# A change to a kernel

A Trainium2 kernel in raw Bass. Each change is traced through the code before it is run; then its result is given, and at the end why.

## The inputs

From the reference program:

~~~python
kernel_name = 'mk_adaln_d2_jaxref_r8_339e1a'
~~~

The reference program's inputs, by name, type and shape:

~~~text
L0_attn_x: float32 [2, 1024, 128]
L0_attn_W_in: float32 [512, 128]
L0_attn_conv_w: float32 [256, 4]
L0_attn_conv_b: float32 [256]
L0_attn_W_x: float32 [96, 256]
L0_attn_W_dt: float32 [256, 64]
L0_attn_b_dt: float32 [256]
L0_attn_A_log: float32 [256, 16]
L0_attn_D_param: float32 [256]
L0_attn_W_out: float32 [128, 256]
L0_ffn_router_w: float32 [8, 128]
L0_ffn_w1: float32 [8, 512, 128]
L0_ffn_b1: float32 [8, 512]
L0_ffn_w2: float32 [8, 128, 512]
L0_ffn_b2: float32 [8, 128]
L0_c: float32 [2, 128]
L0_wmod: float32 [128, 768]
L1_attn_rms_weight: float32 [128]
L1_attn_w_A: float32 [128, 128]
L1_attn_b_A: float32 [128]
L1_attn_w_x: float32 [128, 128]
L1_attn_w_sidegate: float32 [128, 128]
L1_attn_w_output: float32 [128, 128]
L1_attn_w_o: float32 [128, 128]
L1_ffn_router_w: float32 [16, 128]
L1_ffn_router_bias: float32 [16]
L1_ffn_bank_mag: float32 [16, 128, 256]
L1_ffn_bank_freq: float32 [16, 128, 256]
L1_ffn_bank_phase: float32 [16, 256]
L1_ffn_bank_down: float32 [16, 256, 128]
L1_ffn_norm_w: float32 [128]
L1_c: float32 [2, 128]
L1_wmod: float32 [128, 768]
~~~

## The kernel

This version passes the check below. Parts that the changes do not touch are left out, as marked.

~~~python
from contextlib import ExitStack
import concourse.bass as bass
from concourse import mybir
F32 = mybir.dt.float32
BF16 = mybir.dt.bfloat16
I32 = mybir.dt.int32
ALU = mybir.AluOpType
ACT = mybir.ActivationFunctionType
AX = mybir.AxisListType.X
P = 128
BATCH = 2
T = 2048
NTILE = T // P
CHUNK = 512
NCHUNK = T // CHUNK
CT = CHUNK // P
SEQ = T // BATCH
C = 128
# ... lines 19 to 22 left out
PAD = TAPS - 1
R = 64
E0, F0 = 8, 512
E1, H1 = 16, 256
FK0, FK1 = F0 // P, H1 // P
ST0 = (2 * T + E0 * (P - 1)) // P
ST1 = (2 * T + E1 * (P - 1)) // P
XR = 8
AHEAD0 = 13
PACK = (8, 6)
# ... lines 33 to 39 stand in the diff
NPAIR = (ST1 + 1) // 2
QG = 3
QP = 2 * QG
QUARTERS = NG // QG
MR = 3
LN_EPS = 1e-5
RMS_EPS1 = 1e-5
RMS_EPS2 = 1e-6
BIG = 64.0
# ... lines 49 to 52 left out
PI = 3.141592653589793
# ... lines 54 to 57 left out
XT1, PA, PX, PS, PG, BK1, XT2, SQ1 = range(8)
# ... lines 59 to 61 left out
RANK1 = (PA, PX)
TABLE = (PS, XT2)
# ... lines 64 to 67 left out
TAB = 96
# ... lines 69 to 78 left out
K, NCONST = columns([("ident", P), ("tri", P), ("sel", NS), ("eiota", E1), ("jiota", ST1),
                     ("reset", E1 * NTILE)])
def adaln_two_layers(nc, x, consts, vecs, w_in, conv_rows, w_x, w_dt, w_out, w1, b1, w2, b2, wmod,
                     w4, wo, mf, phase, down, norm_w, rbias1, out):
    h_dram = nc.dram_tensor("h_dram", (T + 1, C), F32, kind="Internal").ap()
    x_slots = nc.dram_tensor("x_slots", (E1 * XS, C), F32, kind="Internal").ap()
    y_dram = [nc.dram_tensor(f"y_dram{l}", (2 * T + n * P, C), F32, kind="Internal").ap()
              for l, n in enumerate((ST0, ST1))]
# ... lines 87 to 90 left out
    with ctx:
        start_at = 16512
        top = [start_at]
        def place(name, shape, dt=F32, at=None):
# ... lines 95 to 98 left out
            end = begin + (size + 31) // 32 * 32
            if at is None:
                top[0] = end
            assert end <= 229344, (name, end)
            return nc.alloc_sbuf_tensor_at(name, shape, dt, offset=begin), end
# ... lines 104 to 111 left out
        hT = put("hT", [P, BATCH, PAD + SEQ])
# ... lines 113 to 133 left out
        rows_i = put("rows_i", [P, 2, ST1], I32)
# ... lines 135 to 137 left out
        p_next = put("p_next", [P, 1])
        spare = put("spare", [P, ST1])
        NPACK = [(n + w - 1) // w for n, w in zip((ST0, ST1), PACK)]
# ... lines 141 to 146 left out
        zero_s, e = place("zero_s", [P, C], at=sc_at)
        ones_c, e = place("ones_c", [P, P], at=e)
        diag_g, e = place("diag_g", [P, BATCH, P], at=e)
        modT = put("modT", [P, BATCH, 4])
# ... lines 151 to 161 left out
        xcmp = put("xcmp", [P, (ST1 + 1) * E1])
# ... lines 163 to 167 left out
        aT, e = place("aT", [P, T], at=f0_at)
        bT, e = place("bT", [P, T], at=e)
        sideT, e = place("sideT", [P, T], at=e)
        gateT, e = place("gateT", [P, T], at=e)
        scanT, e = place("scanT", [P, T], at=e)
# ... lines 173 to 175 left out
        freq, e = place("freq", [P, ST1, H1], at=f0_at)
# ... lines 177 to 225 left out
        j_rows, e = place("j_rows", [P, 2, 2 * ST1, NTILE], BF16, at=e)
        j_hot, e = place("j_hot", [P, 2, ST1, NTILE], BF16, at=e)
        p_rep, e = place("p_rep", [P, P, NTILE], BF16, at=e)
        j_rep, e = place("j_rep", [P, ST1, NTILE], BF16, at=e)
# ... lines 230 to 235 left out
        picked, e = place("picked", [P, ST1], at=e)
        rows_f, e = place("rows_f", [P, 2, ST1], at=e)
# ... lines 238 to 244 left out
        count_i, e = place("count_i", [P, E1 // 2], I32, at=e)
# ... lines 246 to 258 left out
        def bank(b, n=1):
            return ps[:, b, :] if n == 1 else ps[:, b:b + n, :]
        def chunk_of(buf, c):
            at = PAD + c % 2 * CHUNK
            return buf[:, c // 2, at:at + CHUNK]
        def decay_of(g, d):
            return bank(DECAY[(2 * g + d) % 3])
# ... lines 266 to 276 left out
        def z_bank(c, d):
            return FRONT if c else (FRONT, BACK)[d]
        ident = cst[:, K["ident"]]
        conv_b, b_dt, d_skip = vec[:, V["convb"]], vec[:, V["bdt"]], vec[:, V["dskip"]]
        names = ("in_small in_x in_wmod in_ssm in_w1 in_b1 in_l1 in_nw in_down zeros_set h_saved mod_silu mod_ps mod_done "
 "consts_b ln_stats ln_rstd h_ready hT_ps hT_sb conv_ps z_ps xc_ready zs_ready dbl_ps dtlow_sb "
 "dt_ps dt_taken softp_done dt_ready bcf_ready b_rows_saved z_raw xc_raw c_ps a_ready bu_ready scan_done prod_ready prod_pool "
 "sum_done y_ready o_ps x_added logit_ps logit_sb neg_ready pad_zeroed "
 "mask_ready rank_ps pick_exp pick_exp_done tiles_ready j_hot_ready p_hot_ready hi_ready lo_ready table_ps rows_ready "
# ... lines 286 to 292 stand in the diff
        b_loaded = [sem(f"b_loaded{u}") for u in range(BRING)]
        c_loaded = [sem(f"c_loaded{u}") for u in range(CRING)]
        saved = [sem(f"rows_out{u}") for u in range(XR)]
        w1_loaded = [sem(f"w1_loaded{u}") for u in range(WR)]
        def rounds(l, u):
            return l * len(range(u, ST0, XR))
        w1_rounds = [len(range(u, ST0, WR)) for u in range(WR)]
        def experts(engine, l):
            n, w = (E0, E1)[l], PACK[l]
            packs = [engine.value_load(pack_i[TAB:TAB + 1, l, g:g + 1], min_val=0, max_val=n ** w - 1) for g in range(NPACK[l])]
            return lambda j: packs[j // w] // n ** (j % w) % n
        def pair(p):
            return range(2 * p, min(2 * p + 2, ST1))
# ... lines 306 to 309 left out
        def group(g):
            return slice(GT * g, min(GT * (g + 1), ST1))
# ... lines 312 to 316 left out
        def _(sp):
# ... lines 318 to 339 left out
            sp.dma_start(h_dram[0:1, :], zero_s[0:1, :]).then_inc(S["h_saved"], 16)
# ... lines 341 to 363 left out
            for j in range(ST0):
# ... lines 365 to 367 left out
                sp.dma_start(w1r[:, j % WR, :], w1[:, bass.ds(e, 1), :].rearrange("p a f -> p (a f)")).then_inc(w1_loaded[j % WR], 16)
# ... lines 369 to 374 left out
            def load_rows(l, n, c, y):
                if c == 0:
                    for u in range(XR):
                        sp.wait_ge(saved[u], 16 * (rounds(l, u) + len(range(u, n, XR))))
                for k in range(2):
                    at = k * T + c * CHUNK
                    rows = y_dram[l][at:at + CHUNK, :].rearrange("(t p) c -> p t c", p=P)
                    sp.dma_start(y[k][:, c * CT:(c + 1) * CT, :], rows).then_inc(gathered[c], 16)
            for c in range(NCHUNK):
# ... lines 384 to 393 stand in the diff
                if p >= MR:
                    sp.wait_ge(S["mag_ps1"], p - MR + 1)
                for j in pair(p):
                    e = expert1(j)
                    sp.dma_start(mfr[:, j % (2 * MR), :], mf_s[:, bass.ds(e, 1), :].rearrange("p a f -> p (a f)")).then_inc(w1_loaded[p % MR], 16)
            def load_slots(p):
                if p >= SLOT_RINGS:
                    sp.wait_ge(S["xt_ps1"], 2 * (p - SLOT_RINGS) + 4)
                done, _ = slots_loaded(p)
                for j in pair(p):
                    row = expert1(j) * XS + inners[j // PACK[1]] // E1 ** (j % PACK[1]) % E1 * P
                    sp.dma_start(xl1[:, j % (2 * XR), :], x_slots[bass.ds(row, P), :]).then_inc(done, 16)
            for p in range(MR):
                load_weights(p)
            sp.wait_ge(S["spread"], 16 * PICKS)
            sp.wait_ge(S["padded"], 16 * E1)
# ... lines 410 to 416 left out
            for c in range(NCHUNK):
                load_rows(1, ST1, c, y1)
            for c in range(NCHUNK):
                sp.wait_ge(S["o_final"], c + 1)
                sp.dma_start(out_rows[:, c * CT:(c + 1) * CT, :], x_tok[:, c * CT:(c + 1) * CT, :]).then_inc(S["stored"], 16)
            sp.wait_ge(S["stored"], 16 * NCHUNK)
        @block.gpsimd
        def _(pool):
            chain = [0]
            def then(ins):
                chain[0] += 1
                ins.then_inc(S["pool_chain"], 1)
                pool.wait_ge(S["pool_chain"], chain[0])
            def take_rows(j):
# ... lines 431 to 435 left out
                pool.indirect_dma_start(xl0[:, j % (2 * XR), :], None, h_dram,
                                        bass.IndirectOffsetOnAxis(ap=rows_i[:, 0, j:j + 1], axis=0)).then_inc(loaded[u], 16)
            def put_rows(l, j, ys, slots, copied):
# ... lines 439 to 442 left out
                pool.indirect_dma_start(y_dram[l], bass.IndirectOffsetOnAxis(ap=rows_i[:, 1, j:j + 1], axis=0),
# ... lines 444 to 447 left out
            for l, n in enumerate((E0, E1)):
                for i in range(PACK[l]):
                    pool.memset(pack_w[:, l, i:i + 1], float(n ** i))
# ... lines 451 to 457 left out
            pool.memset(zero_s[:, :], 0.0).then_inc(S["zeros_set"], 1)
            pool.memset(hT[:, :, 0:PAD], 0.0).then_inc(S["pad_zeroed"], 1)
# ... lines 460 to 497 left out
            for j in range(ST0):
                put_rows(0, j, ys0, XR, j + 3)
                if j + AHEAD0 < ST0:
# ... lines 501 to 520 left out
            def spread_rows(c, k):
                pool.wait_ge(S["slots_ready"], c + 1)
                pool.wait_ge(S["rows1"], c + 1)
                for t in range(c * CT, (c + 1) * CT):
                    pool.indirect_dma_start(x_slots, bass.IndirectOffsetOnAxis(ap=slot_i[:, k, t:t + 1], axis=0),
                                            h_tok[:, t, :], None).then_inc(S["spread"], 16)
# ... lines 527 to 536 left out
            for j in range(ST1):
                put_rows(1, j, ys1, 2 * XR, j // 2 + 1)
        @block.scalar
        def _(act):
            chain = [0]
            def then(ins):
                chain[0] += 1
                ins.then_inc(S["act_chain"], 1)
                act.wait_ge(S["act_chain"], chain[0])
            LOG_EXP, SILU_TANH_SIN, SIGMOID = "natural_log_exp_and_others", "silu_and_others", "sigmoid_and_others"
            def rstd(s, c):
                act.wait_ge(S["ln_stats"], s * NCHUNK + c + 1)
                if s == 0:
                    then(nc.scalar.activation(ln_rs[:, c, :], ln_m2[:, c, :], ACT.Ln, bias=vec_eps(LN_EPS), scale=1.0 / C))
                else:
                    then(nc.scalar.activation(ln_rs[:, c, :], ln_mv[:, c, :, 1], ACT.Ln, bias=vec_eps(LN_EPS)))
                nc.scalar.activation(ln_rs[:, c, :], ln_rs[:, c, :], ACT.Exp, scale=-0.5).then_inc(S["ln_rstd"], 1)
# ... lines 554 to 562 left out
            def columns_first(c):
                act.wait_ge(S["hT_ps"], c + 1)
                act.wait_ge(S["pad_zeroed"], 1)
                nc.scalar.activation(chunk_of(hT, c), bank(TP), ACT.Copy).then_inc(S["hT_sb"], 1)
            def z_copy(c, d):
# ... lines 568 to 570 left out
                nc.scalar.activation(zsT[:, c % 2, d, :], bank(z_bank(c, d)), ACT.Copy).then_inc(S["z_raw"], 1)
            def conv_copy(c, d):
                act.wait_ge(S["conv_ps"], 2 * c + d + 1)
                nc.scalar.activation(xcT[:, c % 2, d, :], bank(conv_bank(c, d)), ACT.Identity,
                                     bias=conv_b[:, d:d + 1]).then_inc(S["xc_raw"], 1)
# ... lines 576 to 584 left out
            def low_and_rows(c):
# ... lines 586 to 589 left out
                nc.scalar.activation(dtlow[:, :], ps[0:R, b, :], ACT.Copy).then_inc(S["dtlow_sb"], 1)
                nc.scalar.activation(bc_f[:, c % 2, :], ps[R:R + 2 * NS, b, :], ACT.Copy).then_inc(S["bcf_ready"], 1)
            def dt_parts(c, d):
# ... lines 593 to 598 left out
                nc.scalar.activation(dtT[:, c % 2, d, :], bank(b), ACT.Relu, bias=b_dt[:, d:d + 1])
                nc.scalar.activation(softp[:, d, :], bank(b), ACT.Abs, bias=b_dt[:, d:d + 1]).then_inc(S["dt_taken"], 1)
            def dt_logs(c, d):
                act.wait_ge(S["dt_taken"], 2 * c + d + 1)
                then(nc.scalar.activation(softp[:, d, :], softp[:, d, :], ACT.Exp, scale=-1.0))
                nc.scalar.activation(bank(dt_bank(d)), softp[:, d, :], ACT.Ln, bias=1.0).then_inc(S["softp_done"], 1)
            def decays(g):
# ... lines 606 to 608 left out
                for d in range(ND):
                    if 2 * g + d >= 3:
                        act.wait_ge(S["scan_done"], 2 * g + d - 2)
                    nc.scalar.activation(decay_of(g, d), dtT[:, c % 2, d, :], ACT.Exp,
                                         scale=neg_a[:, d, n:n + 1]).then_inc(S["a_ready"], 1)
            def carry_out(g):
                c, n = divmod(g, NS)
                act.wait_ge(S["scan_done"], 2 * g + 2)
                nc.scalar.activation(carry[:, :, n:n + 1], hs[:, g % RING, :, CHUNK - 1:CHUNK], ACT.Copy).then_inc(S["carried"], 1)
            def normed_rows(c):
                act.wait_ge(S["rs1"], c + 1)
                for t in range(CT):
                    ins = nc.scalar.activation(h_tok[:, c * CT + t, :], x_tok[:, c * CT + t, :], ACT.Identity,
                                               bias=ln_nmr[:, c, t:t + 1], scale=ln_rs[:, c, t:t + 1])
                ins.then_inc(S["xhat1"], 1)
            def columns_out(c):
# ... lines 625 to 628 left out
                nc.scalar.activation(hR[:, :], bank(BACK), ACT.Identity, bias=modT0[:, b, 1:2], scale=modT0[:, b, 0:1]).then_inc(S["hT_sb"], 1)
# ... lines 630 to 645 left out
            nc.scalar.activation(modT0[:, :, :], ps[:, Y_BANK, 0:BATCH * 2].rearrange("p (b k) -> p b k", k=2), ACT.Copy)
# ... lines 647 to 664 left out
                if n in after and c:
                    after[n](c - 1)
            after[8](NCHUNK - 1)
            act.wait_ge(S["modT_ps"], 2)
            nc.scalar.activation(modT[:, :, :], ps[:, C_BANK, MOD_AT:MOD_AT + BATCH * 4].rearrange("p (b k) -> p b k", k=4), ACT.Copy)
            nc.scalar.activation(phaseT[:, :, :], ps[:, C_BANK, PHASE_AT:PHASE_AT + FK1 * E1].rearrange("p (e k) -> p e k", k=FK1), ACT.Identity,
                                 bias=eps_s[:, 2:3], scale=1.0 / (2 * PI)).then_inc(S["phase_ready"], 1)
            nc.scalar.activation(b1T[:, :, :], ps[:, C_BANK, 0:FK0 * E0].rearrange("p (e k) -> p e k", k=FK0), ACT.Copy).then_inc(S["b1_ready"], 1)
            after[12](NCHUNK - 1)
# ... lines 674 to 685 stand in the diff
            def first_half(j):
                e = expert(j)
                act.wait_ge(S["up_ps0"], j + 1)
                for k in range(FK0 // 2):
                    ins = nc.scalar.activation(ht0[:, j % 2, k * P:(k + 1) * P], ps[:, 2 + j % 2, k * P:(k + 1) * P], ACT.Relu,
                                               bias=b1T[:, bass.ds(e, 1), k])
                ins.then_inc(S["first_sb0"], 1)
            act.wait_ge(S["tiles_ready"], 1)
            act.wait_ge(S["b1_ready"], 1)
# ... lines 695 to 697 left out
            for j in range(ST0):
                first_half(j)
                if j + 2 < ST0:
                    copy_xt0(j + 2)
            act.wait_ge(S["in_f1"], 16 * E1)
            nc.scalar.activation(mf_s[:, :, H1:2 * H1], mf_s[:, :, H1:2 * H1], ACT.Copy, scale=1.0 / (2 * PI)).then_inc(S["bank_scaled"], 1)
            act.preload_act_table_set(LOG_EXP)
            def normed(c, rs_done, counted, done):
                act.wait_ge(S[rs_done], counted + c + 1)
                for t in range(CT):
                    ins = nc.scalar.activation(h_tok[:, c * CT + t, :], x_tok[:, c * CT + t, :], ACT.Identity,
                                               bias=ln_nmr[:, c, t:t + 1], scale=ln_rs[:, c, t:t + 1])
                ins.then_inc(S[done], 1)
            def columns_in(c):
                b = c // 2
                act.wait_ge(S["t1_ps"], c + 1)
                act.wait_ge(S["prep_done"], 1)
                nc.scalar.activation(chunk_of(hT, c), bank(XT1), ACT.Identity, bias=modT[:, b, 1:2], scale=modT[:, b, 0:1]).then_inc(S["hT1"], 1)
                if c:
                    act.wait_ge(S["ss_ps"], c)
                nc.scalar.activation(sq1[:, :], bank(XT1), ACT.Square, bias=modT[:, b, 1:2], scale=modT[:, b, 0:1]).then_inc(S["sq1"], 1)
            def rms_columns(c):
# ... lines 720 to 737 stand in the diff
                                     ACT.Copy).then_inc(S["rows1"], 1)
            def normed_in(c):
                normed(c, "rs1", NCHUNK, "xhat1")
            def normed_out(c):
                normed(c, "rs2", 0, "xhat2")
            normed_in(0)
            columns_in(0)
            normed_in(1)
            rms_columns(0)
            columns_in(1)
            normed_in(2)
            rms_columns(1)
            columns_in(2)
            normed_in(3)
            rms_columns(2)
            columns_in(3)
            rms_columns(3)
            act.preload_act_table_set(SIGMOID)
            sigmoids(0)
            sigmoids(1)
# ... lines 758 to 764 stand in the diff
                normed_out(c)
                columns_router(c)
# ... lines 767 to 773 stand in the diff
                nc.scalar.activation(xt1[:, p % 2, 0:n], ps[:, p % 2, 0:n], ACT.Copy).then_inc(S["xt_sb1"], 1)
            def freq_abs(p):
                g, n = p // 2, len(pair(p))
                at = p % 2 * 2
                act.wait_ge(S["freq_ps1"], p + 1)
                if g >= 2:
                    act.wait_ge(S["theta1"], g - 1)
                nc.scalar.activation(fabs[:, g % 2, at:at + n, :].rearrange("p a h -> p (a h)"), ps[:, 2 + p % 2 * 2, 0:n * H1],
                                     ACT.Abs).then_inc(S["up_abs1"], 1)
            def mag_copy(p):
# ... lines 784 to 787 left out
                nc.scalar.activation(mag[:, at:at + n, :].rearrange("p a h -> p (a h)"), ps[:, 3 + p % 2 * 2, 0:n * H1],
                                     ACT.Copy).then_inc(S["mag_sb1"], 1)
            def softplus_tail(g):
                f = fabs[:, g % 2, 0:group(g).stop - group(g).start, :]
                act.wait_ge(S["up_abs1"], 2 * g + 2)
                nc.scalar.activation(f, f, ACT.Exp, scale=-2 * PI).then_inc(S["soft_e1"], 1)
                act.wait_ge(S["soft_e1"], g + 1)
                nc.scalar.activation(f, f, ACT.Ln, bias=1.0).then_inc(S["soft_l1"], 1)
            def trig(g):
# ... lines 797 to 799 left out
                nc.scalar.activation(freq[:, group(g), :], freq[:, group(g), :], ACT.Sin, scale=-TURN).then_inc(S["trig1"], 1)
# ... lines 801 to 820 left out
            def squares(c):
                act.wait_ge(S["o_mix"], c + 1)
                for t in range(c * CT, (c + 1) * CT):
                    ins = nc.scalar.activation(o1sq[:, t, :], o1[:, t, :], ACT.Square, scale=C ** -0.5, accum_out=ssum[:, t:t + 1])
                ins.then_inc(S["o_sq"], 1)
                ss = ssum[:, c * CT:(c + 1) * CT]
                act.wait_ge(S["o_sq"], c + 1)
                then(nc.scalar.activation(ss, ss, ACT.Ln, bias=vec_eps(RMS_EPS2)))
                nc.scalar.activation(ss, ss, ACT.Exp, scale=-0.5).then_inc(S["o_rstd"], 1)
            def weigh_second(c):
                act.wait_ge(gathered[c], 16 * 4)
                for t in range(c * CT, (c + 1) * CT):
                    ins = nc.scalar.activation(y1[0][:, t, :], y1[0][:, t, :], ACT.Copy, scale=wts[:, 0, t:t + 1])
# ... lines 834 to 842 left out
        def _(pe):
# ... lines 844 to 861 left out
            def table(l, st):
                b = TABLE[l]
                for k in range(2):
                    pe.wait_ge(S["hi_ready"], 2 * l + k + 1)
                    pe.wait_ge(S["lo_ready"], 2 * l + k + 1)
                    for t in range(NTILE):
                        if t % (NTILE // 2) == 0:
                            pe.wait_ge(S["p_hot_ready"], 4 * l + 2 * k + t // (NTILE // 2) + 1)
                        last = nc.tensor.matmul(ps[:, b, 0:2 * st], p_hot[:, k, :, t], j_rows[:, k, 0:2 * st, t],
# ... lines 871 to 875 left out
            for lb, (q0, q1) in enumerate(((1, 2), (3, 4), (5, 6), (7, 0))):
                w = wmod_s[:, lb // BATCH, :]
                nc.tensor.matmul(bank(q0), sc_wide[:, lb, :], w[:, 0:CHUNK], start=True, stop=True)
                nc.tensor.matmul(ps[:, q1, 0:2 * C], sc_wide[:, lb, :], w[:, CHUNK:6 * C], start=True, stop=True).then_inc(S["mod_ps"], 1)
            pe.wait_ge(S["mod_done"], 1)
            def z_half(c, d):
# ... lines 882 to 886 left out
                nc.tensor.matmul(bank(z_bank(c, d)), win_s[:, DIN + d * P:DIN + (d + 1) * P], hT[:, b, lo:lo + CHUNK],
                                 start=True, stop=True).then_inc(S["z_ps"], 1)
            def conv(c, d):
                pe.wait_ge(S["hT_sb"], c + 1)
                pe.wait_ge(S["w_scaled"], 1)
# ... lines 892 to 894 left out
                for k in range(TAPS):
                    last = nc.tensor.matmul(bank(conv_bank(c, d)), wconv[:, k, d * P:(d + 1) * P], hT[:, b, lo + k:lo + k + CHUNK],
# ... lines 897 to 903 left out
            def dt_rows(c, d):
# ... lines 905 to 911 left out
                nc.tensor.matmul(bank(dt_bank(d)), wdt_s[:, d * P:(d + 1) * P], dtlow[:, :], start=True, stop=True).then_inc(S["dt_ps"], 1)
            def c_row(g):
# ... lines 914 to 916 left out
                nc.tensor.matmul(bank(C_BANK), sel_f[:, n // 2, :], bc_f[:, c % 2, :], start=True, stop=True).then_inc(S["c_ps"], 1)
            def add_up(g):
                n = g % NS
                for d in range(ND):
                    last = nc.tensor.matmul(bank(Y_BANK + d), ident, prod[:, g % RING, d, :], start=n == 0, stop=n == NS - 1)
                last.then_inc(S["sum_done"], 1)
            def skip(c, d):
                nc.tensor.matmul(bank(Y_BANK + d), diag_d[:, d, :], xcT[:, c % 2, d, :], start=False, stop=False)
# ... lines 925 to 1004 left out
            table(0, ST0)
# ... lines 1006 to 1018 left out
            def down0(j):
# ... lines 1020 to 1024 left out
                for k in range(FK0):
                    last = nc.tensor.matmul(ps[:, 6 + j % 2, 0:C], ht0[:, j % 2, k * P:(k + 1) * P],
                                            w2_s[:, bass.ds(e, 1), k, :].rearrange("p a c -> p (a c)"), start=k == 0, stop=k == FK0 - 1)
# ... lines 1028 to 1034 left out
            for j in range(ST0):
                up0(j)
                if j + 2 < ST0:
# ... lines 1038 to 1040 left out
            down0(ST0 - 1)
            pe.wait_ge(S["prep_done"], 1)
            def rows_in(c):
                pe.wait_ge(S["xhat1"], NCHUNK + c + 1)
                if c:
                    pe.wait_ge(S["sq1"], c)
                for t in range(CT):
                    last = nc.tensor.transpose(ps[:, XT1, t * P:(t + 1) * P], h_tok[:, c * CT + t, :], ident)
                last.then_inc(S["t1_ps"], 1)
            def mean_square(c):
                pe.wait_ge(S["sq1"], c + 1)
# ... lines 1052 to 1060 stand in the diff
            def project_back(c):
                pe.wait_ge(S["gated_y"], c + 1)
                if c:
                    pe.wait_ge(S["x1_added"], c)
                h = chunk_of(hT, c)
                for t in range(CT):
                    nc.tensor.matmul(ps[:, BK1, t * P:(t + 1) * P], gateT[:, c * CHUNK + t * P:c * CHUNK + (t + 1) * P],
                                     wo_g[:, c // 2, :], start=True, stop=False)
                    last = nc.tensor.matmul(ps[:, BK1, t * P:(t + 1) * P], h[:, t * P:(t + 1) * P], diag_g[:, c // 2, :],
                                            start=False, stop=True)
                last.then_inc(S["o1_ps"], 1)
            def rows_router(c):
                pe.wait_ge(S["xhat2"], c + 1)
                if c:
                    pe.wait_ge(S["hT2"], c)
                for t in range(CT):
                    last = nc.tensor.transpose(ps[:, XT2, t * P:(t + 1) * P], h_tok[:, c * CT + t, :], ident)
                last.then_inc(S["t2_ps"], 1)
            def score_second(c):
                pe.wait_ge(S["hT2"], c + 1)
                pe.wait_ge(S["xn1"], NCHUNK)
                if c >= 2:
                    pe.wait_ge(S["logit_sb"], NCHUNK + c - 1)
                h = chunk_of(hT, c)
                for t in range(CT):
                    last = nc.tensor.matmul(ps[:, SCORE[c % 2], t * E1:(t + 1) * E1], h[:, t * P:(t + 1) * P], vec[:, V["rw1"]], start=True, stop=True)
                last.then_inc(S["logit_ps"], 1)
            def rows_modulated(c):
                if c < 2:
                    pe.wait_ge(S[("p4_side", "p4_gate")[c]], NCHUNK)
                else:
                    pe.wait_ge(S["rows1"], c - 1)
                h = chunk_of(hT, c)
                for t in range(CT):
                    last = nc.tensor.transpose(ps[:, (PS, PG)[c % 2], t * P:(t + 1) * P], h[:, t * P:(t + 1) * P], ident)
                last.then_inc(S["back_ps"], 1)
            def ranks_second(c):
                b, n = RANK1[c % 2], CT + (c + 1 == NCHUNK)
                if c < 2:
                    pe.wait_ge(S[("p4_a", "b_gated")[c]], NCHUNK)
                else:
                    pe.wait_ge(S["slots_ready"], c - 1)
                for t in range(c * CT):
                    rows = mask_b[:, t * E1:(t + 1) * E1].unsqueeze(1).broadcast_to([P, n, E1])
                    nc.tensor.matmul(ps[:, b, 0:n * E1].rearrange("p (t e) -> p t e", e=E1), ones_b[:, :], rows, start=t == 0, stop=False)
                pe.wait_ge(S["mask_ready"], c + 2)
                m = mask_b[:, c * CT * E1:(c + 1) * CT * E1]
                nc.tensor.matmul(ps[:, b, 0:CT * E1], under_b[:, :], m, start=c == 0, stop=False)
                for t in range(1, n):
                    last = nc.tensor.matmul(ps[:, b, t * E1:n * E1], ones_b[:, :], m[:, 0:(n - t) * E1], start=False, stop=t == n - 1)
                last.then_inc(S["rank_ps"], 1)
            rows_in(0)
# ... lines 1113 to 1141 stand in the diff
            ranks_second(2)
            ranks_second(3)
            table(1, ST1)
            pe.wait_ge(S["tiles_ready"], 2)
            expert1 = experts(pe, 1)
            def turn_pair(p):
                done, base = slots_loaded(p)
                pe.wait_ge(done, base + 16 * len(pair(p)))
                for j in pair(p):
# ... lines 1151 to 1166 left out
            def down_pair(p):
# ... lines 1168 to 1170 left out
                for j in pair(p):
                    e = expert1(j)
                    for k in range(FK1):
                        last = nc.tensor.matmul(ps[:, 6 + p % 2, j % 2 * C:(j % 2 + 1) * C], mag[:, j % (2 * QG * GT), k * P:(k + 1) * P],
                                                down_s[:, bass.ds(e, 1), k, :].rearrange("p a c -> p (a c)"), start=k == 0, stop=k == FK1 - 1)
# ... lines 1176 to 1193 left out
        def _(dve):
            chain = [0]
            def then(ins):
                chain[0] += 1
                ins.then_inc(S["dve_chain"], 1)
                dve.wait_ge(S["dve_chain"], chain[0])
# ... lines 1200 to 1212 left out
            def modulate(c, scale, shift):
                h = h_tok[:, c * CT:(c + 1) * CT, :]
                wide = lambda k: mod[:, 0, c // 2, k, :].unsqueeze(1).broadcast_to([P, CT, C])
                then(nc.vector.tensor_tensor(h, h, wide(scale), ALU.mult))
# ... lines 1217 to 1244 left out
            def best_second(c):
# ... lines 1246 to 1273 left out
                nc.vector.scalar_tensor_tensor(out=slot_i[:, :, ts], in0=best_e[:, :, ts], scalar=float(XS), in1=rank_f[:, :, ts],
                                               op0=ALU.mult, op1=ALU.add).then_inc(S["slots_ready"], 1)
# ... lines 1276 to 1294 left out
            def scales(st):
                j3 = cst[:, K["jiota"]]
                p8 = p_iota[:, :].rearrange("p (a b) -> p a b", b=E1)
                then(nc.vector.scalar_tensor_tensor(out=p8, in0=j3[:, 0:P // E1].unsqueeze(2).broadcast_to([P, P // E1, E1]), scalar=-float(E1),
# ... lines 1299 to 1301 left out
                then(nc.vector.tensor_scalar(j_rep[:, 0:st, :], j3[:, 0:st].unsqueeze(2).broadcast_to([P, st, NTILE]), float(P), None, ALU.mult))
            def choose(e_n):
# ... lines 1304 to 1312 left out
                tile_ends(e_n, route[:, 5, 0:n].rearrange("p (e t) -> p e t", t=NTILE)[:, :, NTILE - 1])
                then(nc.vector.tensor_tensor(route[:, 5, 0:n], route[:, 5, 0:n], ps[:, 1, 0:n], ALU.subtract))
                then(nc.vector.tensor_tensor(et(5), et(5), tiles_e[:, 1, 0:e_n].unsqueeze(2).broadcast_to([P, e_n, NTILE]), ALU.add))
                two = route[:, 6:8, 0:n]
                then(nc.vector.tensor_tensor(two, route[:, 1:3, 0:n], route[:, 5, 0:n].unsqueeze(1).broadcast_to([P, 2, n]), ALU.mult))
# ... lines 1318 to 1326 left out
            def tile_ends(e_n, tot):
                then(nc.vector.tensor_scalar(tiles_e[:, 0, 1:e_n + 1], tot, P / 2 - 0.5, MAGIC_P, ALU.add, ALU.add))
                then(nc.vector.tensor_tensor_scan(tiles_e[:, 1, 0:e_n + 1], minus_m[:, 0:e_n + 1], tiles_e[:, 0, 0:e_n + 1], 0.0, ALU.add, ALU.add))
            def one_hots(l, st):
                then(nc.vector.tensor_scalar(slot_m[:, :, :], slot_f[:, :, :], 0.5 - P / 2, MAGIC_P, ALU.add, ALU.add))
                nc.vector.tensor_scalar(tile_of[:, :, :], slot_m[:, :, :], MAGIC_P, None, ALU.subtract)
                then(nc.vector.scalar_tensor_tensor(out=row_of[:, :, :], in0=slot_m[:, :, :], scalar=-MAGIC_P, in1=slot_f[:, :, :],
                                                    op0=ALU.add, op1=ALU.subtract))
                for k in range(2):
                    nc.vector.tensor_tensor(j_hot[:, k, 0:st, :], j_rep[:, 0:st, :], tile_of[:, k, :].unsqueeze(1).broadcast_to([P, st, NTILE]),
                                            ALU.is_equal).then_inc(S["j_hot_ready"], 1)
# ... lines 1338 to 1343 stand in the diff
                                                ALU.is_equal).then_inc(S["p_hot_ready"], 1)
            def packed(l, of, out):
                g, w = NPACK[l], PACK[l]
                packs = of[TAB:TAB + 1, 0:g * w].rearrange("p (g i) -> p g i", i=w)
                then(nc.vector.tensor_tensor(packs, packs, pack_w[TAB:TAB + 1, l, 0:w].unsqueeze(1).broadcast_to([1, g, w]), ALU.mult))
                then(nc.vector.tensor_reduce(pack_f[TAB:TAB + 1, 0:g], packs, axis=AX, op=ALU.add))
                return nc.vector.tensor_copy(out, pack_f[TAB:TAB + 1, 0:g])
            def tile_list(l, e_n, st):
                cmp = xcmp[TAB:TAB + 1, 0:st * e_n].rearrange("p (j e) -> p j e", e=e_n)
                ends = tiles_e[TAB:TAB + 1, 1, 1:e_n + 1].unsqueeze(1).broadcast_to([1, st, e_n])
                then(nc.vector.scalar_tensor_tensor(out=cmp, in0=cst[TAB:TAB + 1, K["jiota"]][:, 0:st].unsqueeze(2).broadcast_to([1, st, e_n]),
                                                    scalar=float(P), in1=ends, op0=ALU.mult, op1=ALU.is_ge))
                then(nc.vector.tensor_reduce(tile_f[TAB:TAB + 1, 0:st], cmp, axis=AX, op=ALU.add))
                if l:
                    inner = inner_f[TAB:TAB + 1, 0:st]
                    then(nc.vector.tensor_tensor(cmp, cmp, ends, ALU.mult))
                    then(nc.vector.tensor_reduce(inner, cmp, axis=AX, op=ALU.max))
                    then(nc.vector.scalar_tensor_tensor(out=inner, in0=inner, scalar=-1.0 / P, in1=cst[TAB:TAB + 1, K["jiota"]][:, 0:st],
                                                        op0=ALU.mult, op1=ALU.add))
                    then(nc.vector.scalar_tensor_tensor(out=inner, in0=tile_f[TAB:TAB + 1, 0:st], scalar=float(e_n), in1=inner,
                                                        op0=ALU.is_lt, op1=ALU.mult))
                    then(packed(1, inner_f, inner_i[TAB:TAB + 1, :]))
                then(nc.vector.tensor_scalar(tile_f[TAB:TAB + 1, 0:st], tile_f[TAB:TAB + 1, 0:st], float(e_n - 1), None, ALU.min))
                packed(l, tile_f, pack_i[TAB:TAB + 1, l, 0:NPACK[l]]).then_inc(S["tiles_ready"], 1)
            def table_rows(l, st):
                b = TABLE[l]
                dve.wait_ge(S["table_ps"], l + 1)
                then(nc.vector.tensor_copy(picked[:, 0:st], ps[:, b, st:2 * st]))
                then(nc.vector.scalar_tensor_tensor(out=picked[:, 0:st], in0=ps[:, b, 0:st], scalar=float(P), in1=picked[:, 0:st],
                                                    op0=ALU.mult, op1=ALU.add))
                nc.vector.tensor_scalar(rows_f[:, 0, 0:st], picked[:, 0:st], T + 0.5, -float(T), ALU.is_ge, ALU.mult)
                then(nc.vector.scalar_tensor_tensor(out=rows_f[:, 1, 0:st], in0=picked[:, 0:st], scalar=0.0, in1=spare[:, 0:st],
                                                    op0=ALU.is_equal, op1=ALU.mult))
                nc.vector.tensor_tensor(rows_i[:, 0, 0:st], rows_f[:, 0, 0:st], picked[:, 0:st], ALU.add)
                nc.vector.scalar_tensor_tensor(out=rows_i[:, 1, 0:st], in0=picked[:, 0:st], scalar=-1.0, in1=rows_f[:, 1, 0:st],
# ... lines 1379 to 1411 left out
            for lb, (q0, q1) in enumerate(((1, 2), (3, 4), (5, 6), (7, 0))):
                dve.wait_ge(S["mod_ps"], lb + 1)
                m = mod[:, lb // BATCH, lb % BATCH, :, :].rearrange("p k c -> p (k c)")
                nc.vector.tensor_copy(m[:, 0:CHUNK], bank(q0))
# ... lines 1416 to 1423 left out
            nc.vector.tensor_tensor(wconv[:, :, :], win_s[:, 0:DIN].unsqueeze(1).broadcast_to([P, TAPS, DIN]), convr_s[:, :, :],
                                    ALU.mult).then_inc(S["w_scaled"], 1)
# ... lines 1426 to 1439 left out
            def dt_and_u(c, d):
                q = c % 2
                dve.wait_ge(S["softp_done"], 2 * c + d + 1)
                then(nc.vector.tensor_tensor(dtT[:, q, d, :], dtT[:, q, d, :], bank(dt_bank(d)), ALU.add))
# ... lines 1444 to 1462 left out
            def products(g):
# ... lines 1464 to 1467 left out
                nc.vector.tensor_tensor(prod[:, g % RING, :, :], hs[:, g % RING, :, :],
                                        bank(C_BANK).unsqueeze(1).broadcast_to([P, ND, CHUNK]),
                                        ALU.mult).then_inc(S["prod_ready"], 1)
            def gate_y(c):
# ... lines 1472 to 1475 left out
                nc.vector.tensor_tensor(yT[:, :, :], bank(Y_BANK, 2), zsT[:, c % 2, :, :], ALU.mult).then_inc(S["y_ready"], 1)
            def add_x(c):
                dve.wait_ge(S["o_ps"], c + 1)
                xs = x_tok[:, c * CT:(c + 1) * CT, :]
                nc.vector.tensor_tensor(xs, xs, bank(out_bank(c)).rearrange("p (t c) -> p t c", c=C), ALU.add).then_inc(S["x_added"], 1)
# ... lines 1481 to 1487 left out
            then(nc.vector.tensor_reduce(p_next[:, :], cst[:, K["tri"]], axis=AX, op=ALU.add))
            then(nc.vector.tensor_scalar(p_next[:, :], p_next[:, :], -1.0, float(P), ALU.mult, ALU.add))
            then(nc.vector.tensor_scalar(spare[:, :], cst[:, K["jiota"]], float(P), float(2 * T), ALU.mult, ALU.add))
            then(nc.vector.tensor_scalar(spare[:, :], spare[:, :], p_next[:, 0:1], None, ALU.add))
# ... lines 1492 to 1504 left out
            scales(ST0)
# ... lines 1506 to 1511 left out
            one_hots(0, ST0)
            tile_list(0, E0, ST0)
            table_rows(0, ST0)
# ... lines 1515 to 1517 left out
            def second_half(j):
                e = expert(j)
                dve.wait_ge(S["up_ps0"], j + 1)
                for k in range(FK0 // 2, FK0):
                    ins = nc.vector.tensor_scalar(ht0[:, j % 2, k * P:(k + 1) * P], ps[:, 4 + j % 2, k % 2 * P:(k % 2 + 1) * P],
                                                  b1T[:, bass.ds(e, 1), k], 0.0, ALU.add, ALU.max)
                ins.then_inc(S["second_sb0"], 1)
            def bias_down(j):
# ... lines 1526 to 1529 left out
                nc.vector.tensor_tensor(ys0[:, j % XR, :], ps[:, 6 + j % 2, 0:C], b2_s[:, bass.ds(e, 1), :].rearrange("p a c -> p (a c)"),
# ... lines 1531 to 1543 left out
            for j in range(ST0):
                if j + 1 < ST0:
# ... lines 1546 to 1572 left out
            def rms_scale(c):
                dve.wait_ge(S["rms1"], c + 1)
                nc.vector.tensor_tensor(xnT[:, c, :], xnT[:, c, :], chunk_of(hT, c), ALU.mult).then_inc(S["xn1"], 1)
            def gated_scan(c):
                cs = slice(c * CHUNK, (c + 1) * CHUNK)
                dve.wait_ge(S["p4_side"], c + 1)
                nc.vector.tensor_tensor(bT[:, cs], bank(PX), sideT[:, cs], ALU.mult).then_inc(S["b_gated"], 1)
                dve.wait_ge(S["b_gated"], c + 1)
                dve.wait_ge(S["p4_a"], c + 1)
                then(nc.vector.tensor_tensor_scan(scanT[:, cs], aT[:, cs], bT[:, cs], scanT[:, c * CHUNK - 1:c * CHUNK] if c % 2 else 0.0,
                                                  ALU.mult, ALU.add))
                dve.wait_ge(S["p4_gate"], c + 1)
                nc.vector.tensor_tensor(gateT[:, cs], gateT[:, cs], scanT[:, cs], ALU.mult).then_inc(S["gated_y"], 1)
            def attention_in(c):
                xs = x_tok[:, c * CT:(c + 1) * CT, :]
                dve.wait_ge(S["o1_ps"], c + 1)
                nc.vector.tensor_tensor(xs, xs, bank(BK1).rearrange("p (t c) -> p t c", c=C), ALU.add).then_inc(S["x1_added"], 1)
                dve.wait_ge(S["x1_added"], c + 1)
                moments(c, "ln2")
            experts_in(0)
            experts_in(1)
            experts_in(2)
            rms_scale(0)
            experts_in(3)
            rms_scale(1)
            rms_scale(2)
            rms_scale(3)
            gated_scan(0)
            gated_scan(1)
            attention_in(0)
# ... lines 1603 to 1611 stand in the diff
            best_second(2)
# ... lines 1613 to 1623 stand in the diff
            table_rows(1, ST1)
            weights(1, E1)
            dve.wait_ge(S["tiles_ready"], 2)
            dve.wait_ge(S["phase_ready"], 1)
            expert1 = experts(dve, 1)
            def take_up(p):
                dve.wait_ge(S["up_abs1"], p + 1)
                for j in pair(p):
                    e = expert1(j)
                    ins = nc.vector.scalar_tensor_tensor(out=freq[:, j, :].rearrange("p (k s) -> p k s", s=P),
                                                         in0=ps[:, 2 + p % 2 * 2, j % 2 * H1:(j % 2 + 1) * H1].rearrange("p (k s) -> p k s", s=P),
                                                         scalar=0.0,
                                                         in1=phaseT[:, bass.ds(e, 1), :].rearrange("p a k -> p (a k)").unsqueeze(2).broadcast_to([P, FK1, P]),
# ... lines 1637 to 1696 left out
            nc.vector.tensor_tensor(mod[:, 1, :, GB, :], mod[:, 1, :, GB, :], nw_s[:, :].unsqueeze(1).broadcast_to([P, BATCH, C]),
                                    ALU.mult).then_inc(S["dve_chain"], 1)
            chain[0] += 1
            def result(c):
                ss = ssum[:, c * CT:(c + 1) * CT]
                ts = slice(c * CT, (c + 1) * CT)
                dve.wait_ge(S["o_rstd"], c + 1)
# ... lines 1704 to 1707 left out
                nc.vector.tensor_tensor(x_tok[:, ts, :], x_tok[:, ts, :], o1[:, ts, :], ALU.add).then_inc(S["o_final"], 1)
            mix(0, 1, y1, o1).then_inc(S["o_mix"], 1)
            dve.wait_ge(S["dve_chain"], chain[0])
            for c in range(1, NCHUNK):
                mix(c, 1, y1, o1).then_inc(S["o_mix"], 1)
                result(c - 1)
            result(NCHUNK - 1)
def kernel(**inputs):
# ... lines 1716 to 1724 left out
    vecs = np.concatenate([
        flat(halves(w["L0_attn_conv_w"])), flat(halves(w["L0_attn_conv_b"])), flat(halves(w["L0_attn_b_dt"])),
        flat(halves(w["L0_attn_A_log"])), flat(halves(w["L0_attn_D_param"])), w["L0_c"].T, w["L1_c"].T,
        w["L1_attn_rms_weight"][:, None], w["L1_attn_b_A"][:, None], w["L0_ffn_router_w"].T, w["L1_ffn_router_w"].T], axis=1)
# ... lines 1729 to 1734 left out
    consts[:, K["jiota"]] = np.arange(ST1)
    consts[:, K["reset"]] = np.arange(E1 * NTILE) % NTILE != 0
    arrays = {
        "x": w["L0_attn_x"].reshape(T, C),
        "consts": consts,
        "vecs": vecs,
        "w_in": w["L0_attn_W_in"].T,
        "conv_rows": w["L0_attn_conv_w"].T,
        "w_x": halves(w["L0_attn_W_x"].T),
        "w_dt": w["L0_attn_W_dt"].T,
        "w_out": halves(w["L0_attn_W_out"].T),
# ... lines 1746 to 1764 left out
    out = nc.dram_tensor("out_0", (T, C), F32, kind="ExternalOutput").ap()
# ... lines 1766 to 1768 left out
~~~

## The check

Each version is built for the chip and then run in the instruction-level simulator with its race detector on. The run must end, and the outputs must be finite and agree with the reference within bounds. A version can fail by a data race, a semaphore race, a deadlock, NaN or inf, wrong values, a read of memory that it has not written, or a refusal by the build. The simulator fills memory that was never written with NaN and refuses most reads of bytes that still belong to an earlier tile.

## Change 1, to the kernel above

~~~diff
--- before.py
+++ after.py
@@ -33,7 +33,7 @@
 WR = 3
 PICKS = 2 * NTILE
 XS = T + P
-COUNT = T + 1
+COUNT = 2 * T
 ROWS_AHEAD = 5
 GT = 4
 NG = (ST1 + GT - 1) // GT
@@ -286,7 +286,7 @@
  "xt_ps0 xt_sb0 up_ps0 first_sb0 second_sb0 dn_ps0 dn_sb0 b1_ready "
  "modT_ps prep_done y_scaled ln1 rs1 rms1 rs2 xhat1 t1_ps hT1 sq1 ss_ps xn1 o1_ps x1_added ln2 xhat2 t2_ps hT2 rows1 p4_ps p4_a p4_side p4_gate gated_y b_gated carried in_f1 "
  "xt_ps1 xt_sb1 freq_ps1 mag_ps1 up_abs1 mag_sb1 up_sb1 soft_e1 soft_l1 theta1 whole1 turned1 trig1 hid1 dn_ps1 dn_sb1 "
- "o_mix o_sq o_rstd o_final stored slots_ready back_ps spread padded act_chain dve_chain pool_chain phase_ready bank_scaled w_scaled").split()
+ "o_mix o_sq o_rstd o_final stored slots_ready back_ps spread padded counts_ready act_chain dve_chain pool_chain phase_ready bank_scaled w_scaled").split()
         S = {n: sem(n) for n in names}
         loaded = [sem(f"rows_loaded{u}") for u in range(XR)]
         gathered = [sem(f"gathered{c}") for c in range(NCHUNK)]
@@ -384,10 +384,6 @@
                 load_rows(0, ST0, c, y0)
             sp.wait_ge(S["tiles_ready"], 2)
             sp.wait_ge(S["bank_scaled"], 1)
-            counts = [sp.value_load(count_i[TAB:TAB + 1, g:g + 1], min_val=0, max_val=COUNT * COUNT - 1) for g in range(E1 // 2)]
-            for e in range(E1):
-                n = counts[e // 2] // COUNT ** (e % 2) % COUNT
-                sp.dma_start(x_slots[bass.ds(n + e * XS, P), :], zero_s[:, :]).then_inc(S["padded"], 16)
             expert1 = experts(sp, 1)
             inners = [sp.value_load(inner_i[TAB:TAB + 1, g:g + 1], min_val=0, max_val=E1 ** PACK[1] - 1) for g in range(NPACK[1])]
             def load_weights(p):
@@ -674,12 +670,10 @@
             after[14](NCHUNK - 1)
             act.wait_ge(S["pick_exp"], 1)
             nc.scalar.activation(route[:, 8, 0:E0 * NTILE], route[:, 8, 0:E0 * NTILE], ACT.Exp).then_inc(S["pick_exp_done"], 1)
-            def weigh_rows(l, st):
-                for k in range(2):
-                    act.wait_ge(S["j_hot_ready"], 2 * l + k + 1)
-                    nc.scalar.activation(j_rows[:, k, st:2 * st, :], j_hot[:, k, 0:st, :], ACT.Copy,
-                                         scale=p_next[:, 0:1]).then_inc(S["lo_ready"], 1)
-            weigh_rows(0, ST0)
+            for k in range(2):
+                act.wait_ge(S["j_hot_ready"], k + 1)
+                nc.scalar.activation(j_rows[:, k, ST0:2 * ST0, :], j_hot[:, k, 0:ST0, :], ACT.Copy,
+                                     scale=p_next[:, 0:1]).then_inc(S["lo_ready"], 1)
             def copy_xt0(j):
                 act.wait_ge(S["xt_ps0"], j + 3)
                 nc.scalar.activation(xt0[:, j % 2, :], ps[:, j % 2, 0:P], ACT.Copy).then_inc(S["xt_sb0"], 1)
@@ -720,18 +714,20 @@
                 act.wait_ge(S["ss_ps"], c + 1)
                 then(nc.scalar.activation(xnT[:, c, :], bank(SQ1), ACT.Ln, bias=eps_s[:, 0:1]))
                 nc.scalar.activation(xnT[:, c, :], xnT[:, c, :], ACT.Exp, scale=-0.5).then_inc(S["rms1"], 1)
+            def columns_router(c):
+                b = c // 2
+                act.wait_ge(S["t2_ps"], c + 1)
+                nc.scalar.activation(chunk_of(hT, c), bank(XT2), ACT.Identity, bias=modT[:, b, 3:4], scale=modT[:, b, 2:3]).then_inc(S["hT2"], 1)
             def sigmoids(c):
                 cs = slice(c * CHUNK, (c + 1) * CHUNK)
                 act.wait_ge(S["p4_ps"], 4 * c + 2)
                 nc.scalar.activation(sideT[:, cs], bank(PS), ACT.Sigmoid).then_inc(S["p4_side"], 1)
+                if c + 1 == NCHUNK:
+                    columns_router(0)
                 act.wait_ge(S["p4_ps"], 4 * c + 3)
                 nc.scalar.activation(aT[:, cs], bank(PA), ACT.Sigmoid, bias=vec[:, V["ba"]]).then_inc(S["p4_a"], 1)
                 act.wait_ge(S["p4_ps"], 4 * c + 4)
                 nc.scalar.activation(gateT[:, cs], bank(PG), ACT.Sigmoid).then_inc(S["p4_gate"], 1)
-            def columns_router(c):
-                b = c // 2
-                act.wait_ge(S["t2_ps"], c + 1)
-                nc.scalar.activation(chunk_of(hT, c), bank(XT2), ACT.Identity, bias=modT[:, b, 3:4], scale=modT[:, b, 2:3]).then_inc(S["hT2"], 1)
             def rows_out(c):
                 act.wait_ge(S["back_ps"], c + 1)
                 nc.scalar.activation(h_tok[:, c * CT:(c + 1) * CT, :].rearrange("p t c -> p (t c)"), bank((PS, PG)[c % 2]),
@@ -758,7 +754,6 @@
             sigmoids(2)
             normed_out(0)
             sigmoids(3)
-            columns_router(0)
             rows_out(0)
             act.preload_act_table_set(LOG_EXP)
             for c in range(1, NCHUNK):
@@ -767,7 +762,11 @@
                 rows_out(c)
             act.wait_ge(S["pick_exp"], 2)
             nc.scalar.activation(route[:, 8, 0:NTILE], route[:, 8, 0:NTILE], ACT.Exp).then_inc(S["pick_exp_done"], 1)
-            weigh_rows(1, ST1)
+            act.wait_ge(S["counts_ready"], 1)
+            counts = [act.value_load(count_i[TAB:TAB + 1, g:g + 1], min_val=0, max_val=T * COUNT + T) for g in range(E1 // 2)]
+            for e in range(E1):
+                n = counts[e // 2] // COUNT if e % 2 else counts[e // 2] % COUNT
+                act.dma_start(x_slots[bass.ds(n + e * XS, P), :], zero_s[:, :]).then_inc(S["padded"], 16)
             def copy_xt1(p):
                 n = len(pair(p)) * P
                 act.wait_ge(S["xt_ps1"], 2 * p + len(pair(p)) + 2)
@@ -1052,9 +1051,9 @@
                 if c:
                     pe.wait_ge(S["xn1"], c)
                 nc.tensor.matmul(bank(SQ1), ones_c[:, :], sq1[:, :], start=True, stop=True).then_inc(S["ss_ps"], 1)
-            def project_in(c):
+            def project_in(c, first=0, end=4):
                 pe.wait_ge(S["xn1"], c + 1)
-                for m, b, free in ((1, PX, "b_gated"), (2, PS, "p4_side"), (0, PA, "p4_a"), (3, PG, "p4_gate")):
+                for m, b, free in ((1, PX, "b_gated"), (2, PS, "p4_side"), (0, PA, "p4_a"), (3, PG, "p4_gate"))[first:end]:
                     if c:
                         pe.wait_ge(S[free], c)
                     nc.tensor.matmul(bank(b), w4_s[:, m, :], xnT[:, c, :], start=True, stop=True).then_inc(S["p4_ps"], 1)
@@ -1113,29 +1112,30 @@
             mean_square(0)
             rows_in(1)
             mean_square(1)
-            project_in(0)
             rows_in(2)
             mean_square(2)
             rows_in(3)
             mean_square(3)
+            project_in(0)
             project_in(1)
             project_back(0)
             project_in(2)
             project_back(1)
-            project_in(3)
+            project_in(3, 0, 2)
             rows_router(0)
+            project_in(3, 2, 4)
+            score_second(0)
             project_back(2)
-            score_second(0)
             rows_modulated(0)
+            ranks_second(0)
             project_back(3)
             rows_router(1)
             score_second(1)
             rows_modulated(1)
-            ranks_second(0)
             rows_router(2)
+            ranks_second(1)
             score_second(2)
             rows_modulated(2)
-            ranks_second(1)
             rows_router(3)
             score_second(3)
             rows_modulated(3)
@@ -1338,6 +1338,9 @@
                     dve.wait_ge(S["j_hot_ready"], 2 * l + k + 1)
                     nc.vector.tensor_tensor(j_rows[:, k, 0:st, :], j_hot[:, k, 0:st, :],
                                             hi_b[:, k * NTILE:(k + 1) * NTILE].unsqueeze(1).broadcast_to([P, st, NTILE]), ALU.mult).then_inc(S["hi_ready"], 1)
+                    if l:
+                        nc.vector.tensor_scalar(j_rows[:, k, st:2 * st, :], j_hot[:, k, 0:st, :], p_next[:, 0:1], None,
+                                                ALU.mult).then_inc(S["lo_ready"], 1)
                     for h in range(2):
                         ts = slice(h * NTILE // 2, (h + 1) * NTILE // 2)
                         nc.vector.tensor_tensor(p_hot[:, k, :, ts], p_rep[:, :, ts], row_of[:, k, ts].unsqueeze(1).broadcast_to([P, P, NTILE // 2]),
@@ -1603,9 +1606,9 @@
             gated_scan(2)
             attention_in(1)
             gated_scan(3)
-            attention_in(2)
             dve.wait_ge(S["in_nw"], 32)
             best_second(0)
+            attention_in(2)
             attention_in(3)
             best_second(1)
             scales(ST1)
@@ -1613,11 +1616,11 @@
             best_second(3)
             nc.vector.tensor_tensor(route[:, 8, 0:NTILE], m12[:, 1, :], m12[:, 0, :], ALU.subtract).then_inc(S["pick_exp"], 1)
             totals = ps[:, RANK1[(NCHUNK - 1) % 2], CT * E1:(CT + 1) * E1]
-            tile_ends(E1, totals)
             then(nc.vector.tensor_copy(count_f[TAB:TAB + 1, :], totals[TAB:TAB + 1, :]))
             two = count_f[TAB:TAB + 1, :].rearrange("p (g i) -> p i g", i=2)
-            then(nc.vector.scalar_tensor_tensor(out=count_i[TAB:TAB + 1, :], in0=two[:, 1, :], scalar=float(COUNT), in1=two[:, 0, :],
-                                                op0=ALU.mult, op1=ALU.add))
+            nc.vector.scalar_tensor_tensor(out=count_i[TAB:TAB + 1, :], in0=two[:, 1, :], scalar=float(COUNT), in1=two[:, 0, :],
+                                           op0=ALU.mult, op1=ALU.add).then_inc(S["counts_ready"], 1)
+            tile_ends(E1, totals)
             tile_list(1, E1, ST1)
             slots_second()
             one_hots(1, ST1)
~~~

### Trace

1. The diff, in its order.
 - `COUNT` goes from 2049 to 4096, and a semaphore `counts_ready` is added.
 - SP loses the `count_i` loads and the 16 padding DMAs from `zero_s` to `x_slots`.
 - `weigh_rows` becomes a layer 0 loop on Activation.
 - `columns_router(0)` (bank XT2, `hT` chunk 0, `hT2`) moves into `sigmoids(3)`.
 - Activation gains `counts_ready`, eight `value_load`s and the padding DMAs (`padded`). Its `weigh_rows(1, ST1)` goes.
 - `project_in` can be split. The PE order moves `project_in(0)`, `rows_router(0)`, `score_second(0)`, `ranks_second(0)` and `ranks_second(1)`.
 - DVE writes `j_rows[:, k, st:2*st]` in layer 1 (`lo_ready`), runs `best_second(0)` before `attention_in(2)`, and puts the counts ahead of `tile_ends`.

2. Packing. A token picks two different experts, so a count is at most 2048. The packed value is at most 2048*4096+2048 = 8,390,656, which is under 2^24 and exact in DVE's fp32. It equals `T * COUNT + T`. Even e takes `% COUNT`, odd e takes `// COUNT`, matching `in0=two[:, 1, :]` as the high part.

3. Bounds of `bass.ds(n + e * XS, P)`, with XS = 2176 and 34816 rows. For e=15, n is at most 2048: 2048+32640+128 = 34816, which fits exactly. For e=14, even a loose range of 4095 gives 4095+30464+128 = 34687. Both fit.

4. Count writes. `count_f` is written under `then`, so its reader follows a wait. The `count_i` writer now increments `counts_ready` instead of `dve_chain`. It no longer goes through `then`, so `chain[0]` is not raised for it either, and later chain counts stay consistent. Activation waits `counts_ready` 1 before `value_load`. The counts need only `totals`, already used at that point, so moving them ahead of `tile_ends` is harmless.

5. Can `count_i` be overwritten before Activation reads it? The old SP read came after `tiles_ready` 2 and was unordered with `slots_second`, `one_hots` and `table_rows`, so their targets cannot be its bytes. `take_up` writes `freq` only after `up_abs1`, which Activation increments after its loads in program order. `load_slots` waits `padded`, which follows the loads. A new freedom is `load_weights(0..2)`, which fills `mfr` without waiting for Activation's loads. The address of `mfr` is left out. It was already unordered with `picked` and `rows_f`, placed before `count_i`, so an overlap is not shown.

6. Padding DMAs on Activation. A DMA issued from ACT is HWDGE, and a plain fp32 SBUF to DRAM copy is legal there. Is `zero_s` written first? Pool sets it just before the `hT` memset that increments `pad_zeroed`, and `columns_first` waits for that on Activation. The two memsets cover the same partitions, each core taking its own 16 in order. Target rows start at n, while spread rows have ranks below n, so they are disjoint. SP's `wait_ge(S["padded"], 16 * E1)` = 256 matches 16 DMAs, and only the full total is awaited.

7. `lo_ready` now has two incrementing engines. Activation brings it to 1 and 2. PE waits 1 and 2 in `table(0)`, and its `table_ps` increment is waited on in `table_rows(0, ST0)` before DVE reaches layer 1. DVE then brings it to 3 and 4, for PE's waits 2*1+k+1 = 3, 4. The increments and waits are ordered.

8. The new `tensor_scalar` reads `j_hot` after DVE's `j_hot_ready` wait. Its scalar is `p_next`, an fp32 [P, 1] set in the setup. 0 or 1 times an integer up to 128 is exact in bf16. `table_ps` 1 also closes the write-after-read against `table(0)`. Activation lost the waits `j_hot_ready` 3 and 4. Its next writes follow `xt_ps1`, which PE reaches after `table(1)`, itself behind `hi_ready`, `lo_ready` and `p_hot_ready`. Ordering survives.

9. `project_in(0)` now follows `mean_square(3)`. The `mean_square` waits on `xn1` need only Activation's `rms_columns` and DVE's `rms_scale`, and Activation reaches `sigmoids(0)` after `rms_columns(3)`. Nothing there waits on `p4_ps` early.

10. Last projection. Activation runs `sigmoids(2)`, `normed_out(0)`, `sigmoids(3)`.
 - PE's `project_in(3, 0, 2)` takes `p4_ps` to 14 = 4*3+2, which releases the PS sigmoid.
 - `rows_router(0)` needs `xhat2` 1, already issued ahead of it, and DVE does `attention_in(0)` after `o1_ps` 1.
 - `columns_router(0)` then meets `t2_ps` 1. PE goes on to PA and PG with `p4_a` 3 and `p4_gate` 3, from `sigmoids(2)`, giving `p4_ps` 15 and 16 as awaited.
 - There is no cycle. `hT` chunk 0 was last read by `project_back(0)`, earlier on PE than the transpose behind `t2_ps` 1. MATMULs complete in order. DVE's read is behind `xn1`.

11. `score_second(0)` waits `hT2` 1 and `xn1` 4. `SCORE` is left out. `xn1` 4 covers the SQ1 readers, and `ss_ps` 4 behind it covers the XT1 readers through `sq1`. BK1 would already have collided in the old order.

12. Rank order. DVE after `gated_scan(3)` enters `best_second(0)`; PE has run `score_second(0)`. `project_back(2)` needs `gated_y` 3 and `x1_added` 2, both earlier on DVE. `rows_modulated(0)` needs `p4_side` 4. `ranks_second(0)` needs `p4_a` 4 and `mask_ready` 2. Even if `best_second(0)` waits for that rank, PE reaches it without `attention_in(2)`. `project_back(3)` then needs `x1_added` 3, from `attention_in(2)`, released by `o1_ps` 3.

13. Middle and last trips. `ranks_second(1)` needs `b_gated` 4 and `mask_ready` 3. `best_second(1)` needs `score_second(1)` and `attention_in(3)`, whose `project_back(3)` is earlier on PE. `rows_router(2)` needs `xhat2` 3, after `rows_out(1)` and `back_ps` 2, already issued. `score_second(2)` waits `logit_sb` 5, from `best_second(0)`. `ranks_second(2)` and `(3)` keep their positions.

14. Does `best_second(0)` write bytes still read? Its body is mostly left out. It no longer follows `o1_ps` 3, so `gateT` chunk 2 may still be live. The old order already ran it with chunk 3 unread by PE, and no printed line puts its scratch over `gateT`.

15. Weighing. Counts, banks and queue orders close, with no deadlock found. The riskiest new access is Activation's `value_load` of `count_i`, closed by `act.wait_ge(S["counts_ready"], 1)`. The unseen placements of `mfr` and the router scratch leave a small chance of a race. The forecast is that the version should pass.

Verdict before the run: it passes the check (chance of passing: 87 in 100).

### Result

The version passed the check. It also gave the right result on a Trainium2 chip.

## Why change 1 passed

A near version deadlocked:

~~~text
DeadlockException: Deadlock detected!
simulate(): machine quiescent with 65 timeline(s) still parked — deadlock:
  core 0 I-11574: parked on SemWait { wait: SyncWait { sync_type: semaphore, id: 149, ant_name: Some("rank_ps"), wait_mode: sem_ge_imm, wait_value: Some(2), wait_reg: None }, receive_overhead_ns: 7 }
  core 0 I-2921: parked on SemWait { wait: SyncWait { sync_type: semaphore, id: 182, ant_name: Some("ln2"), wait_mode: sem_ge_imm, wait_value: Some(3), wait_reg: None }, receive_overhead_ns: 35 }
[cut]
~~~

From that version to this one:

~~~diff
--- before.py
+++ after.py
@@ -1128,7 +1128,7 @@
             project_back(2)
             rows_modulated(0)
+            ranks_second(0)
             project_back(3)
             rows_router(1)
-            ranks_second(0)
             score_second(1)
             rows_modulated(1)
~~~

The tightest place is the loop between PE and DVE around chunk 0's ranks. DVE now runs `best_second(0)` before `attention_in(2)`. On PE, `project_back(3)` waits `pe.wait_ge(S["x1_added"], c)` with c = 3, and only `attention_in(2)` supplies that third increment. `ranks_second(0)` must therefore be issued before `project_back(3)`, and this version has it there.

The near version had it after `project_back(3)` and `rows_router(1)`. Its message shows I-11574 parked on `rank_ps` 2, likely DVE inside `best_second(0)`, whose wait line is left out. The cycle is: `best_second(0)` needs `ranks_second(0)`, which stands behind `project_back(3)`, which needs `attention_in(2)`, which stands behind `best_second(0)`. I-2921 is parked on `ln2` 3, whose wait line is left out (the printed `rstd` waits `ln_stats`). `attention_in(2)` calls `moments(c, "ln2")`, so this is likely a wait for the same missing `attention_in(2)`, and a victim.

The moved `ranks_second(0)` needs only `p4_a` 4 and `mask_ready` 2, neither of which needs `attention_in(2)`. In the original kernel `attention_in(2)` came before `best_second(0)`, so the later rank position was safe.

The rule comes from the code's waits and the message: each engine meets its waits in program order, and no increment may stand behind a wait that depends on it.

The trace in hindsight. The forecast was right. Step 12 decided it: it tested the case where `best_second(0)` waits for its rank and found that PE reaches `ranks_second(0)` without `attention_in(2)`. The near version's `rank_ps` 2 message supports that assumed wait. Recounted: 2048*4096+2048 = 8,390,656; 2048+32640+128 = 34816; `p4_ps` 14 after the split projection; `logit_sb` 5 for `score_second(2)`. Steps 5, 11 and 14 rested on left-out placements of `mfr`, `SCORE` and the router scratch. The pass under the race detector turned up no conflict there in the simulator; the chip run showed a right result.

To carry over. When one engine's consumer of a result is moved ahead of other work, check that the producing engine issues that result before any wait on the work now delayed. Here that means `ranks_second(0)` before the `x1_added` 3 wait in `project_back(3)`.
